# A change to a kernel

A Trainium2 kernel in raw Bass. Each change is traced through the code before it is run; then its result is given, and at the end why.

## The inputs

From the reference program:

~~~python
kernel_name = 'mk_audio_tower_d1_tok_audfeat256_r4_a49ae5'
~~~

The reference program's inputs, by name, type and shape:

~~~text
x: float32 [32, 4, 250]
L0_tok_W1: float32 [64, 4]
L0_tok_b1: float32 [64]
L0_tok_W2: float32 [64, 64]
L0_tok_b2: float32 [64]
L0_tok_W3: float32 [64, 4]
L0_tok_b3: float32 [64]
L0_tok_W4: float32 [64, 64]
L0_tok_b4: float32 [64]
L0_attn_e: float32 [4, 512, 64]
L0_attn_p: float32 [512, 64]
L0_attn_ln_scale: float32 [64]
L0_attn_W_q: float32 [8, 64, 64]
L0_attn_W_k: float32 [8, 64, 64]
L0_attn_W_v: float32 [8, 64, 64]
L0_attn_W_o: float32 [64, 512]
L0_attn_gamma: float32 [1, 8, 1, 1]
L0_ffn_gate_w: float32 [64, 16]
L0_ffn_gate_b: float32 [16]
L0_ffn_w1: float32 [16, 64, 128]
L0_ffn_b1: float32 [16, 128]
L0_ffn_w2: float32 [16, 128, 64]
L0_ffn_b2: float32 [16, 64]
L0_ffn_gamma: float32 [64]
L0_ffn_beta: float32 [64]
~~~

## The kernel

This version passes the check below. Parts that the changes do not touch are left out, as marked.

~~~python
from contextlib import ExitStack
import numpy as np
import concourse.bass as bass
from concourse import mybir
ALU = mybir.AluOpType
ACT = mybir.ActivationFunctionType
AX = mybir.AxisListType
F32 = mybir.dt.float32
F32R = mybir.dt.float32r
BF16 = mybir.dt.bfloat16
ds = bass.ds
B, D_IN, L = 32, 4, 250
D = 64
H = 8
E = 16
F = 128
G = 16
R = 128 // E
STEPS = 8
T = L // 2
PAIRS = B // 2
C = 2 * L
CH = 4
NCHUNK = PAIRS * CH
LANES = 4
ROUNDS = 2
LP = PAIRS // (ROUNDS * LANES)
EPS = 1e-5
BIG = 3.0e38
PARTS = 3
XROWS = PARTS * PARTS * D_IN
AROWS = XROWS + PARTS
HALF = 64
XK = HALF + AROWS
ONES2 = 1.0019378662109375
Q_ROW, ONE_ROW, K_ROW, S_ROWS = 64, 80, 96, 112
C_IDENT = 0
C_W1, C_W2, C_MS1, C_MS2 = 128, 129, 130, 131
C_IND = 132
C_II = C_IND + H
C_COLS = C_II + D
def constants():
# ... lines 43 to 53 left out
    c[:, C_II:C_II + D] = np.tile(np.eye(D), (2, 1))
# ... lines 55 to 58 left out
def build(nc, cst, xin, xparts, acws, w24, wqT, wkT, wvT, woT, wq, wk, gam, lns,
          gw, gb, w1, b1, w2, b2, fg, fb, out):
    with ExitStack() as ctx:
        def sb(name, shape, dt=F32):
            return ctx.enter_context(nc.sbuf_tensor(name, shape, dt))
        def sem(name):
            return ctx.enter_context(nc.semaphore(name))
        def f32(ap):
            return ap.bitcast(F32)
        bank = [ctx.enter_context(nc.psum_tensor(f"bank{i}", [128, 512], F32)) for i in range(8)]
# ... lines 69 to 72 left out
        gam_sb, lns_sb = sb("gam_sb", [128, H]), sb("lns_sb", [T, D])
        gw_sb, gb_sb = sb("gw_sb", [D, E]), sb("gb_sb", [T, E])
        b1_sb, nb1 = sb("b1_sb", [128, G]), sb("nb1", [128, G])
        w1_sb, w2_sb = sb("w1_sb", [128, G, 128]), sb("w2_sb", [128, G, D])
# ... lines 77 to 96 left out
        qkw = sb("qkw", [T, CH, S_ROWS])
        lg = sb("lg", [T, 8, CH, E])
        top = sb("top", [T, 12, CH])
        desc = sb("desc", [T, E])
        wtok = sb("wtok", [T, CH, E, R])
# ... lines 102 to 106 left out
        def phase(*tensors):
            with ExitStack() as scope:
                return [[scope.enter_context(nc.sbuf_tensor(f"{name}{j}", shape, dt)) for j in range(n)]
                        for name, n, shape, dt in tensors]
# ... lines 111 to 153 left out
        b_y, b_f, b_half, b_res = sem("b_y"), sem("b_f"), sem("b_half"), sem("b_res")
        c_ln, c_hn, c_xt, c_s1, c_lg, c_gate, c_e, c_wt, c_wbs = (
            sem(n) for n in ("c_ln", "c_hn", "c_xt", "c_s1", "c_lg", "c_gate", "c_e", "c_wt", "c_wbs"))
        c_up, c_relu, c_gated, c_gatep, c_dn = (sem(n) for n in ("c_up", "c_relu", "c_gated", "c_gatep", "c_dn"))
        c_inv, c_yz, c_yl, c_yh, c_y, c_f, c_yt, c_fin, c_gres, c_pout, c_out, c_half = (
            sem(n) for n in ("c_inv", "c_yz", "c_yl", "c_yh", "c_y", "c_f", "c_yt", "c_fin", "c_gres", "c_pout", "c_out", "c_half"))
        def full(t):
            return t[tuple(slice(None) for _ in t.shape)]
        def gate_count(p, n):
            first = min(n, 13) + max(0, n - 16)
            return n if p == 0 else GATE + (p - 1) * (GATE - 3) + first
        def wait(eng, s, value):
            if not (isinstance(value, int) and value <= 0):
                eng.wait_ge(s, value)
        W_LOADS = [(wqv_sb[0:64, :, :], wqT), (wko_sb[0:64, :, :], wkT),
                   (wqv_sb[64:128, :, :], wvT), (wko_sb[64:128, :, :], woT)]
        S_LOADS = [(c_sb, cst), (acws_sb, acws)]
        A_LOADS = [(w24_sb, w24), (gam_sb, gam)]
        B_LOADS = [(wraw[:, 0, :], wq), (wraw[:, 1, :], wk), (lns_sb, lns), (gw_sb, gw), (gb_sb, gb),
                   (w1_sb, w1), (b1_sb, b1), (w2_sb, w2), (b2raw, b2), (fg_sb, fg), (fb_sb, fb)]
        def steps(step, first):
            for p in range(first, PAIRS + 2):
                step(p, p % 2, 0 <= p - 2, 0 <= p - 1 < PAIRS, p < PAIRS, p + 1 < PAIRS)
        def first_step(p):
            return p == 1
        def lane_step(t):
            return t % LANES, t // LANES
        def units_at(t):
            return [(k, s) for k, (at, s) in enumerate(FIRST_UNITS) if at == t]
        def lane_out(j):
            return bank[2 * j + 1][0:T, :].rearrange("p (c a d) -> p a c d", c=CH, a=2)
        def tokens_a(j, i):
            return h_all[:, 2 * LANES * CH * i:2 * LANES * CH * (i + 1), :]\
                .rearrange("p (a k c) d -> p a k c d", a=2, k=LANES)[:, :, j, :, :]
        def is_g(k):
            return k >= 8 and k % 2 == 0
        def score_bank(n):
            return bank[(6, 5, 7)[n % 3]]
        def unit_bank(k):
            return bank[2 + UNIT_BANKS[UNIT_ORDER.index(k)]]
        def ev_count(p, k):
            return 16 * p + (k if p == 0 else UNIT_ORDER.index(k)) + 1
        def units(v):
            return UNIT_ORDER[slice(0, 0) if v == 0 else slice(3 * (v - 1), 3 * v) if v < 3 else slice(2 * v, 2 * v + 2)]
        def valid(q):
            return 0 <= q < PAIRS
        def wait_read(eng, q, g):
            n_act = sum(k <= g for k in ACT_GROUPS)
            if g in ACT_GROUPS:
                wait(eng, c_relu, len(ACT_GROUPS) * q + n_act)
            else:
                wait(eng, c_gated, (G - len(ACT_GROUPS)) * q + g + 1 - n_act)
        def wait_gated(eng, q, g):
            if g in ACT_GROUPS:
                wait(eng, c_gatep, len(ACT_GROUPS) * q + sum(k <= g for k in ACT_GROUPS))
            else:
                wait_read(eng, q, g)
        def up_bank(g):
            return bank[4 + g % 4]
        def replicate(eng, dst, half, rev, p0, n, s, d0):
            cols = slice(p0 * C, (p0 + n) * C)
            src = xparts[rev, :, :].rearrange("p (d c) -> (p d) c", d=D_IN)[:, cols]
            eng.dma_start(dst[half:half + XROWS, d0 * C:(d0 + n) * C],
                          src.unsqueeze(1).to_broadcast([PARTS * D_IN, PARTS, n * C])).then_inc(s, 16)
        def replicas(eng, i, halves):
            for half in halves:
                replicate(eng, xa, half, 1 if half else 0, 2 * LANES * i, 2 * LANES, a_xa[i], 2 * LANES * i)
            for half in halves:
                replicate(eng, xw, half, 0 if half else 1, 2 * LANES * i + LANES, LANES, a_xw[i], LANES * i)
        def wait_scratch(eng):
            eng.wait_ge(a_scr, 16 * PARTS)
            eng.wait_ge(s_prepg, PREP_GX)
            eng.wait_ge(a_ones, 1)
        def spread_count(p):
            return 32 + 64 * p
        def wait_spread(eng, p, u):
            if u >= 2:
                eng.wait_ge(b_dup[u - 2], spread_count(p))
            elif p > 1:
                eng.wait_ge(b_dup[u + 2], spread_count(p - 1))
        def wait_low(eng, p, u):
            if u >= 2:
                eng.wait_ge(b_low[u - 2], 32 * p)
            elif p > 1:
                eng.wait_ge(b_low[u + 2], 32 * (p - 1))
        block = ctx.enter_context(nc.Block())
        @block.sync
        def _(sp):
# ... lines 242 to 247 left out
            for i in range(ROUNDS):
                replicas(sp, i, (0, HALF) if i else (0,))
                if i == 0:
                    for dst, src in B_LOADS:
                        sp.dma_start(full(dst), full(src)).then_inc(ld_b, 16)
            def spread(p, j, u):
                sp.wait_ge(b_ev, ev_count(p, 8 + 2 * u))
                wait(sp, b_sc, 16 * (p - 1))
                for a in range(2):
                    for rows in (slice(0, 64), slice(64, 128)):
                        sp.dma_start(f32(m1[j][rows, 2 * u + a, :]), f32(mtop[u % 2][64 * a:64 * a + 64, :]))\
                            .then_inc(b_dup[u], 16)
                sp.wait_ge(b_gl, 4 * p + u + 1)
                for a in range(2):
                    sp.dma_start(f32(m2[j][0:64, 2 * u + a, :]), f32(mlow[u % 2][64 * a:64 * a + 64, :]))\
                        .then_inc(b_low[u], 16)
            def duplicate(p, j, u):
                if p > 0:
                    spread(p, j, u)
                    return
                sp.wait_ge(b_ev, 16 * p + 9 + 2 * u)
                for a in range(2):
                    sp.dma_start(f32(m1[j][64 - 64 * a:128 - 64 * a, 2 * u + a, :]),
                                 f32(m1[j][64 * a:64 * a + 64, 2 * u + a, :])).then_inc(b_dup[u], 16)
            def step_b(p, j, old2, old, new, ln):
                if new:
                    duplicate(p, j, 0)
                    duplicate(p, j, 1)
                    sp.wait_ge(b_s2, p + 1)
                    wait(sp, b_sc, 16 * (p - 1))
                    for k in range(2):
                        sp.dma_start(f32(m2[j][ONE_ROW + k:ONE_ROW + k + 1, :, :]),
                                     f32(s2[j][Q_ROW + k * H:Q_ROW + (k + 1) * H, :])).then_inc(b_row, 16)
                    duplicate(p, j, 2)
                    duplicate(p, j, 3)
            steps(step_b, 0)
            for i in range(PAIRS):
                if i < PAIRS - 1:
                    sp.wait_ge(c_pout, i + 1)
                else:
                    sp.wait_ge(c_last, 1)
                src = res if i < PAIRS - 1 else res_last
                sp.dma_start(out[ds(i * 2, 2), :, :].rearrange("b (k t) d -> t (b k) d", k=2), src[:, :, :])\
                    .then_inc(c_out, 16)
            sp.wait_ge(c_out, 16 * PAIRS)
        @block.gpsimd
        def _(gp):
            count = [0]
            def done(ins):
                count[0] += 1
                ins.then_inc(s_prepg, 1)
                gp.wait_ge(s_prepg, count[0])
# ... lines 300 to 316 left out
            done(gp.memset(qkw[:, :, ONE_ROW:ONE_ROW + 2], 1.0))
            done(gp.iota(lg[:, 7, 0, :].bitcast(mybir.dt.int32), [[-1, E]], base=E, channel_multiplier=0))
            done(gp.tensor_copy(desc[:, :], lg[:, 7, 0, :].bitcast(mybir.dt.int32)))
            gp.wait_ge(ld_s, 16 * len(S_LOADS))
            gp.wait_ge(ld_b, 16 * len(B_LOADS))
            for j in range(2):
                done(gp.tensor_copy(m2[j][K_ROW:S_ROWS, :, :],
                                    c_sb[K_ROW:S_ROWS, C_IND:C_IND + H].unsqueeze(2).to_broadcast([2 * H, H, C])))
            gp.wait_ge(s_prep, PREP_W)
            for q, src in ((0, 0), (1, 1), (2, 3)):
                done(gp.tensor_copy(wqku_hi[:, q, :], wraw[:, src, :]))
            done(gp.tensor_copy(wg_hi[:, :], wraw[:, 2, :]))
            for q, src in ((0, 0), (1, 1), (2, 3)):
                done(gp.tensor_tensor(wqku_lo[:, q, :], wraw[:, src, :], f32(wqku_hi[:, q, :]), ALU.subtract))
            done(gp.tensor_tensor(wg_lo[:, :], wraw[:, 2, :], f32(wg_hi[:, :]), ALU.subtract))
            done(gp.tensor_scalar(nb1[:, :], b1_sb[:, :], -1.0, None, ALU.mult))
            done(gp.tensor_copy(b1m[:, :], b1_sb[:, :]))
            for g in ACT_GROUPS:
                done(gp.memset(b1m[:, g:g + 1], 0.0))
            done(gp.tensor_tensor(b2p[:, :, :], w2_sb[:, :, :], b1m[:, :].unsqueeze(2).to_broadcast([128, G, D]), ALU.mult))
            for n in (8, 4, 2, 1):
                done(gp.tensor_tensor(b2p[:, 0:n, :], b2p[:, 0:n, :], b2p[:, n:2 * n, :], ALU.add))
            done(gp.tensor_scalar(b2f[:, :], b2raw[:, :], 1.0 / R, None, ALU.mult))
            done(gp.tensor_tensor(b2f[:, :], b2f[:, :], b2p[:, 0, :], ALU.add))
            assert count[0] == PREP_G
            lns4 = lns_sb[:, :].unsqueeze(1).unsqueeze(1).to_broadcast([T, CH, 2, D])
            gneg4 = gneg[0:T, :].unsqueeze(1).unsqueeze(1).to_broadcast([T, CH, 2, H])
            def wide(t):
                return t.unsqueeze(2).to_broadcast([T, CH, D])
            def centred(p, s_out):
                gp.tensor_tensor(hc[:, :, :], h_all[:, ds(p * CH, CH), :], wide(aggr[:, :, 0]), ALU.subtract)\
                    .then_inc(s_out, 1)
            def b_scales(p):
# ... lines 350 to 365 left out
            def b_tokens(p):
                gp.wait_ge(b_inv, 7 * p + 7)
                centred(p, b_hc)
                gp.wait_ge(b_hc, p + 1)
                gp.tensor_tensor(z[:, :, :], hc[:, :, :], wide(inv[:, 6, :]), ALU.mult).then_inc(b_z, 1)
                gp.wait_ge(b_z, p + 1)
                wait(gp, b_xt, p)
                gp.tensor_tensor(xn[:, :, :, :], z[:, :, :].unsqueeze(2).to_broadcast([T, CH, 2, D]),
                                 lns4, ALU.mult).then_inc(b_xn, 1)
            def step_b(p, j, old2, old, new, ln):
# ... lines 376 to 380 left out
                if new:
# ... lines 382 to 389 left out
                    gp.tensor_tensor(
                        qkw[:, :, Q_ROW:Q_ROW + 2 * H].rearrange("p c (a h) -> p c a h", a=2),
                        qk[:, :, 0, :].unsqueeze(2).to_broadcast([T, CH, 2, H]), gneg4, ALU.mult).then_inc(b_qkw, 1)
                    gp.tensor_tensor(
                        qkw[:, :, K_ROW:K_ROW + 2 * H].rearrange("p c (a h) -> p c a h", a=2),
                        qk[:, :, 1, :].unsqueeze(2).to_broadcast([T, CH, 2, H]), gneg4, ALU.mult).then_inc(b_qkw, 1)
                if ln:
                    if p == 0:
# ... lines 398 to 418 left out
            def gate_group(q, g):
                n = len(ACT_GROUPS) * q + ACT_GROUPS.index(g)
                gp.wait_ge(c_relu, n + 1)
                gp.wait_ge(c_wbs, q + 1)
                wait(gp, c_dn, 8 * q + g // 2 - 3)
                gp.tensor_tensor(gated[g % 8][:, :], relu_sb[n % 3][:, :], wb[q % 2][:, :], ALU.mult).then_inc(c_gatep, 1)
            def c_total(q):
                gp.wait_ge(c_yl, q + 1)
                gp.wait_ge(c_yh, q + 1)
                wait(gp, c_f, q)
                gp.tensor_tensor(y_moe[:, :], y_low[:, :], y_high[:, :], ALU.add).then_inc(c_y, 1)
            def c_result(q, n):
                if n == 0:
                    gp.wait_ge(c_yz, q + 1)
                    gp.tensor_tensor(yz[:, 1, :, :], yz[:, 0, :, :], fg_sb[:, :].unsqueeze(1).to_broadcast([T, CH, D]),
                                     ALU.mult).then_inc(c_gres, 1)
                else:
                    gp.wait_ge(c_gres, 2 * q + 1)
                    gp.tensor_tensor(yz[:, 2, :, :], yz[:, 1, :, :], fb_sb[:, :].unsqueeze(1).to_broadcast([T, CH, D]),
                                     ALU.add).then_inc(c_gres, 1)
                    gp.wait_ge(c_gres, 2 * q + 2)
# ... lines 440 to 442 left out
            def step_c(p):
                if p < PAIRS + 2:
                    c_scales(p + 1)
                if p == PAIRS:
                    gp.wait_ge(b_res, PAIRS)
                    gp.tensor_tensor(h_fb[:, :, :], h_all[:, (PAIRS - 1) * CH:PAIRS * CH, :],
                                     fb_sb[:, :].unsqueeze(1).to_broadcast([T, CH, D]), ALU.add).then_inc(c_hfb, 1)
                for n, g in enumerate(ACT_GROUPS):
                    if valid(p - 1):
# ... lines 452 to 461 left out
        def _(act):
            for dst, src in S_LOADS:
                act.dma_start(full(dst), full(src)).then_inc(ld_s, 16)
            for dst, src in W_LOADS:
                act.dma_start(full(dst), full(src)).then_inc(ld_w, 16)
            for dst, src in A_LOADS:
                act.dma_start(full(dst), full(src)).then_inc(ld_a, 16)
            act.wait_ge(a_table, 1)
            act.activation(spare2[:, :], spare[:, :], ACT.Relu)
            wait_scratch(act)
            replicas(act, 0, (HALF,))
            def evac(j, i, k):
                act.wait_ge(a_mm[j], i * STEPS + k + 1)
                ps = bank[2 * j][:, 0:C].rearrange("p (b l) -> p b l", b=2)
                if k < STEPS - 1:
                    act.activation(st_a[j][:, :, 1:L + 1], ps, ACT.Relu).then_inc(a_sa[j], 1)
                else:
                    wait(act, a_c[j], i)
                    act.activation(sh0[j][0:64, :, 1:L], ps[0:64, :, 0:L - 1], ACT.Relu)
                    act.activation(sh1[j][64:128, :, 0:L - 1], ps[64:128, :, L - 2::-1], ACT.Relu)\
                        .then_inc(a_sa[j], 1)
# ... lines 483 to 497 left out
            def round_b(p, j):
                act.wait_ge(b_xt, p + 1)
                wait(act, b_s1, p)
                act.activation(rnd1[:, :], bank[0][:, 0:C], ACT.Copy).then_inc(b_rnd, 1)
                wait(act, b_sc, 16 * (p - 1))
                act.activation(s2[j][0:64, :], bank[0][0:64, 0:C], ACT.Copy).then_inc(b_rnd, 1)
            def round_rows(p):
                act.wait_ge(b_qt, p + 1)
                wait(act, b_s2, p)
                act.activation(rnd2[64:S_ROWS, :], bank[0][64:S_ROWS, 0:C], ACT.Copy).then_inc(b_rnd2, 1)
            def unit(p, j, k, src):
                act.wait_ge(b_pj, ev_count(p, k))
                if is_g(k) and p > 0:
                    u = (k - 8) // 2
                    wait_spread(act, p, u)
                    act.wait_ge(b_gl, 4 * p + u - 1)
                    act.activation(mtop[u % 2][:, :], src[:, 0:C], ACT.Copy).then_inc(b_ev, 1)
                elif is_g(k):
                    for a in range(2):
                        last = act.activation(m1[j][64 * a:64 * a + 64, k - 8 + a, :],
                                              src[64 * a:64 * a + 64, 0:C], ACT.Copy)
                    last.then_inc(b_ev, 1)
                elif k < 8:
                    wait(act, b_sum, 8 * p + k - 1)
                    act.activation(sq[k % 2][:, :, :], src[0:T, :].rearrange("p (h d) -> p h d", h=H), ACT.Square)\
                        .then_inc(b_ev, 1)
                else:
                    wait(act, b_pv, 8 * (p - 1))
                    act.activation(u_sb[j][:, (k - 8) // 2, :], src[0:T, :], ACT.Copy).then_inc(b_ev, 1)
            def first_pair(t):
                if t == FIRST_TOKENS:
                    act.wait_ge(s_prepg, PREP_G)
                    act.wait_ge(b_xt, 1)
                    act.activation(rnd1[:, :], bank[0][:, 0:C], ACT.Copy).then_inc(b_rnd, 1)
                    act.wait_ge(b_rnd, 1)
                    act.activation(s2[0][0:64, :], f32(rnd1[0:64, :]), ACT.Copy).then_inc(b_rnd, 1)
                for k, s in units_at(t):
                    unit(0, 0, k, bank[2 * lane_step(s)[0]])
                if t == FIRST_ROWS:
                    round_rows(0)
# ... lines 538 to 540 left out
            def evac_y(p, b):
                act.wait_ge(b_pv, 8 * p + 4 * b + 4)
                wait(act, b_f, p)
                act.activation(y_att[b][:, :], bank[1][:, 0:L], ACT.Copy).then_inc(b_y, 1)
            def step_b(p, j, old2, old, new, ln):
                def exps(v, c):
                    n = 2 * v + c
                    n += 16 * (p - 1)
                    act.wait_ge(b_sc, n + 1)
                    wait(act, b_pv, 8 * (p - 1) + v + 1 - PROBS)
                    act.activation(prob[(8 * (p - 1) + v) % PROBS][:, :, c, :], score_bank(n)[0:T, 0:C].rearrange("p (h l) -> p h l", h=2),
                                   ACT.Exp).then_inc(b_exp, 1)
# ... lines 553 to 572 left out
            def start_c(v):
                if v == 0:
                    normed(0)
                if v == 1:
                    tokens_c(0)
                if v == 5:
                    gate_weights(0)
                if v == 6:
                    normed(1)
                if v == 7:
                    tokens_c(1)
                    token_weights(0)
            def step_b_tail(p, j, old2, old, new, ln):
                if p == PAIRS + 1:
                    evac_y(p - 2, 1)
                else:
                    step_b(p, j, old2, old, new, ln)
            def tokens_c(q):
                act.wait_ge(c_xt, q + 1)
                if q < 2:
                    act.wait_ge(b_dup[q + 2], spread_count(PAIRS - 1))
                act.activation(cs1[q % 3][:, :], bank[2][:, 0:C], ACT.Copy).then_inc(c_s1, 1)
            def normed(q):
                act.wait_ge(c_inv, 3 * q + 3)
                wait(act, c_xt, q)
                wait(act, c_half, q - 3)
                for c in range(CH):
                    last = act.activation(cxn[q % 4][:, c, :, :], h_all[:, q * CH + c, :].unsqueeze(1).to_broadcast([T, 2, D]),
                                          ACT.Identity, bias=cnb[:, 0, c:c + 1], scale=cinv[:, 0, c:c + 1])
                last.then_inc(c_hn, 1)
            def result(q):
                act.wait_ge(c_inv, 3 * (q + 4) + 3)
                wait(act, c_gres, 2 * q - 1)
                for c in range(CH):
                    last = act.activation(yz[:, 0, c, :], yt[:, c, :], ACT.Identity, bias=cnb[:, 1, c:c + 1],
                                          scale=cinv[:, 1, c:c + 1])
                last.then_inc(c_yz, 1)
            def gate_weights(p):
                act.wait_ge(c_gate, gate_count(p, GATE_D))
                if p == 0:
                    act.activation(top[:, 7, :], top[:, 6, :], ACT.Exp).then_inc(c_e, 1)
                else:
                    act.activation(top[:, 9, :], top[:, 6, :], ACT.Sigmoid, scale=-1.0)
                    act.activation(top[:, 10, :], top[:, 6, :], ACT.Sigmoid).then_inc(c_e, 1)
            def token_weights(p):
                act.wait_ge(c_wt, p + 1)
                wait(act, c_gated, (G - len(ACT_GROUPS)) * (p - 1))
                wait(act, c_gatep, len(ACT_GROUPS) * (p - 1))
                act.activation(wb[p % 2][:, :], bank[3][:, 0:C], ACT.Copy).then_inc(c_wbs, 1)
            def slot_c(p, v):
                q = p - 1
                if v == 3 and valid(p - 2):
                    act.wait_ge(c_dn, 8 * (p - 2) + 8)
                    wait(act, c_y, p - 2)
                    act.activation(y_low[:, :], bank[0][:, 0:C], ACT.Copy).then_inc(c_yl, 1)
                    if p - 2 < PAIRS - 1:
                        act.activation(y_high[:, :], bank[1][:, 0:C], ACT.Copy).then_inc(c_yh, 1)
                if v == 4 and valid(p):
                    gate_weights(p)
                for g in (2 * v, 2 * v + 1):
                    if valid(q) and g in ACT_GROUPS:
                        n = len(ACT_GROUPS) * q + ACT_GROUPS.index(g)
                        act.wait_ge(c_up, 8 * q + v + 1)
                        wait(act, c_gatep, n - 2)
                        act.activation(relu_sb[n % 3][:, :], up_bank(g)[:, 0:C], ACT.Relu, bias=b1_sb[:, g:g + 1])\
                            .then_inc(c_relu, 1)
                if v == 1 and valid(p + 1):
                    normed(p + 1)
                if v == 5 and 0 <= p - 3 < PAIRS - 1:
                    result(p - 3)
                if v == 3 and valid(p + 1):
                    tokens_c(p + 1)
                if v == 6 and valid(p):
                    token_weights(p)
# ... lines 647 to 651 left out
        def _(dve):
            count = [0]
            def done(ins):
                count[0] += 1
                ins.then_inc(s_prep, 1)
                dve.wait_ge(s_prep, count[0])
# ... lines 658 to 661 left out
            dve.wait_ge(a_split, 1)
            dve.tensor_tensor(x_res[:, :, :], x_in[:, :, :], x_part[:, :, 0, :], ALU.subtract).then_inc(a_split, 1)
            dve.wait_ge(a_split, 2)
            dve.tensor_copy(x_part[:, :, 1, :], x_res[:, :, :]).then_inc(a_split, 1)
            dve.wait_ge(a_split, 3)
            dve.tensor_tensor(x_part[:, :, 2, :], x_res[:, :, :], x_part[:, :, 1, :], ALU.subtract).then_inc(a_split, 1)
            dve.wait_ge(ld_s, 16 * len(S_LOADS))
            dve.tensor_tensor(awt[:, 0, 0, :], acws_sb[0:XK, 0, :], acws_sb[0:XK, 1, :], ALU.add)
# ... lines 670 to 677 left out
            def weights():
                dve.wait_ge(ld_a, 16 * len(A_LOADS))
                dve.tensor_scalar(g2[:, :], gam_sb[:, :], 2.0, None, ALU.mult)
                dve.tensor_scalar(gneg[:, :], gam_sb[:, :], -1.0, None, ALU.mult)
                done(dve.tensor_scalar(cap_lo[:, :], gam_sb[:, :], 0.0, None, ALU.is_lt))
                done(dve.tensor_scalar(cap_hi[:, :], cap_lo[:, :], BIG, 1.0, ALU.mult, ALU.add))
                dve.wait_ge(s_wprod, 1)
                dve.tensor_tensor(wraw[:, 2, :].rearrange("p (h d) -> p h d", h=H),
                                  bank[6][:, :].rearrange("p (h d) -> p h d", h=H),
                                  g2[:, :].unsqueeze(2).to_broadcast([128, H, D]), ALU.mult)
                done(dve.tensor_copy(wraw[:, 3, :], bank[7][:, :]))
                assert count[0] == PREP_W
            def evac(j, i, k):
                dve.wait_ge(a_mm[j], i * STEPS + k + 1)
                ps = bank[2 * j + 1][:, 0:C].rearrange("p (b l) -> p b l", b=2)
                if k < STEPS - 1:
                    dve.tensor_scalar(st_b[j][:, :, 1:L + 1], ps, 0.0, None, ALU.max).then_inc(a_sb[j], 1)
                else:
                    wait(dve, a_c[j], i)
                    dve.tensor_scalar(sh1[j][0:64, :, 1:L], ps[0:64, :, 0:L - 1], 0.0, None, ALU.max)
                    dve.tensor_scalar(sh0[j][64:128, :, 0:L - 1], ps[64:128, :, L - 2::-1], 0.0, None, ALU.max)\
                        .then_inc(a_sb[j], 1)
            def body_a(i):
# ... lines 701 to 705 left out
                for j in range(1, LANES, 2):
                    dve.wait_ge(a_c[j], i + 1)
                    wait(dve, a_t[j], i)
                    dve.tensor_scalar(miu[j][:, :], bank[2 * j][:, 0:C], 0.0, None, ALU.max).then_inc(a_miu[j], 1)
                for j in range(0, LANES, 2):
                    dve.wait_ge(a_t[j], i + 1)
                    dve.tensor_copy(tokens_a(j, i), lane_out(j)).then_inc(a_h[j], 1)
            def norm(p, s_ln):
                norm_stats(p, s_ln)
                norm_aggr(p, s_ln)
            def norm_stats(p, s_ln):
                for c in range(CH):
                    last = dve.bn_stats(stats[:, c, :], h_all[:, ds(p * CH + c, 1), :])
                last.then_inc(s_ln, 1)
            def norm_aggr(p, s_ln):
                dve.wait_ge(s_ln, 2 * p + 1)
                wait(dve, b_xn if s_ln is b_ln else c_hn, p)
                dve.memset(spare[:, :], 0.0)
                for c in range(CH):
                    last = dve.bn_aggr(aggr[:, c, :], stats[:, c, :])
                last.then_inc(s_ln, 1)
            def stack_b(p, j):
                dve.wait_ge(b_rnd, 2 * p + (2 if p else 1))
                wait(dve, b_sc, 16 * (p - 1))
                dve.scalar_tensor_tensor(s1[j][:, :], f32(rnd1[:, :]), c_sb[:, C_MS1:C_MS1 + 1],
                                         bank[0][:, 0:C], ALU.mult, ALU.add).then_inc(b_s1, 1)
            def stack_rows(p, j):
                dve.wait_ge(b_rnd2, p + 1)
                dve.scalar_tensor_tensor(s2[j][64:S_ROWS, :], f32(rnd2[64:S_ROWS, :]),
                                         c_sb[64:S_ROWS, C_MS2:C_MS2 + 1], bank[0][64:S_ROWS, 0:C],
                                         ALU.mult, ALU.add).then_inc(b_s2, 1)
            def square_sum(p, n):
                if n == 0:
                    wait(dve, b_qkw, 2 * p)
                dve.wait_ge(b_sum, 8 * p + n + 1)
                dve.tensor_reduce(qk[:, n // 2, n % 2, :], sq2[n % 2][:, :, :], AX.X, ALU.add).then_inc(b_red, 1)
            def low_part(p, j, k, src):
                dve.wait_ge(b_ev, ev_count(p, k))
                if p > 0:
                    u = (k - 8) // 2
                    wait_low(dve, p, u)
                    dve.tensor_tensor(mlow[u % 2][:, :], src[:, 0:C], f32(mtop[u % 2][:, :]), ALU.subtract)\
                        .then_inc(b_gl, 1)
                    return
                for a in range(2):
                    rows, h = slice(64 * a, 64 * a + 64), k - 8 + a
                    last = dve.tensor_tensor(m2[j][0:64, h, :], src[rows, 0:C], f32(m1[j][rows, h, :]), ALU.subtract)
                last.then_inc(b_gl, 1)
            def first_pair(t):
# ... lines 755 to 780 left out
            def residual(p, k):
                rows = h_all[:, ds(p * CH, CH), :]
                part = bank[0][0:T, :].rearrange("p (c a d) -> p c a d", c=CH, a=2)[:, :, k, :]
                if k == 0:
                    dve.wait_ge(b_f, p + 1)
                    dve.tensor_tensor(z2[:, :, :], part, rows, ALU.add).then_inc(b_half, 1)
                else:
                    dve.wait_ge(b_half, p + 1)
                    dve.tensor_tensor(rows, part, z2[:, :, :], ALU.add).then_inc(b_res, 1)
            def step_b(p, j, old2, old, new, ln):
                def caps(v, hh):
                    h = (2 * v + hh) % H
                    dve.wait_ge(b_exp, 16 * (p - 1) + 2 * v + 2)
                    part = prob[(8 * (p - 1) + v) % PROBS][:, hh, :, :]
                    dve.tensor_scalar(part, part, cap_hi[0:T, h:h + 1], cap_lo[0:T, h:h + 1], ALU.min, ALU.max)\
                        .then_inc(b_cap, 1)
                def unit(k):
                    if 2 <= k < 8:
                        square_sum(p, k - 2)
                    if is_g(k):
                        low_part(p, j, k, unit_bank(k))
# ... lines 802 to 829 left out
            def start_c(v):
                if v >= 2:
                    for g in (2 * v - 4, 2 * v - 3):
                        group_c(0, g)
            def c_stats(q):
                for c in range(CH):
                    last = dve.bn_stats(stats[:, c, :], h_all[:, q * CH + c, :])
                last.then_inc(c_ln, 1)
            def c_aggr(q):
                dve.wait_ge(c_ln, 2 * q + 1)
                wait(dve, c_inv, 3 * q)
                for c in range(CH):
                    last = dve.bn_aggr(cagg[:, 0, c, :], stats[:, c, :])
                last.then_inc(c_ln, 1)
            def step_b_tail(p, j, old2, old, new, ln):
                if p == PAIRS + 1:
                    pass
                else:
                    step_b(p, j, old2, old, new, ln)
            def gate_step(p, n):
                def done(ins):
                    ins.then_inc(c_gate, 1)
                def wide(t):
                    return t.unsqueeze(2).to_broadcast([T, CH, E])
                dsc = desc[:, :].unsqueeze(1).to_broadcast([T, CH, E])
                if n == 0:
                    dve.wait_ge(c_lg, p + 1)
                else:
                    dve.wait_ge(c_gate, gate_count(p, n - 1 if n == GATE_D else n))
                if n == 0:
                    parts = bank[3][0:T, 0:CH * E].rearrange("p (c e) -> p c e", c=CH)
                    done(dve.tensor_tensor(lg[:, 0, :, :], parts, gb_sb[:, :].unsqueeze(1).to_broadcast([T, CH, E]),
                                           ALU.add))
                k, src = (0, lg[:, 0, :, :]) if n < 7 else (1, lg[:, 3, :, :])
                if n in (1, 7):
                    done(dve.tensor_reduce(top[:, 2 * k, :], src, AX.X, ALU.max))
                if n in (2, 9):
                    done(dve.tensor_tensor(lg[:, 1, :, :], src, wide(top[:, 2 * k, :]), ALU.is_equal))
                if n in (3, 10):
                    done(dve.tensor_tensor(lg[:, 5, :, :], lg[:, 1, :, :], dsc, ALU.mult))
                if n in (4, 11):
                    done(dve.tensor_reduce(top[:, 2 * k + 1, :], lg[:, 5, :, :], AX.X, ALU.max))
                if n in (5, 12):
                    done(dve.tensor_tensor(lg[:, 2 + 2 * k, :, :], lg[:, 5, :, :], wide(top[:, 2 * k + 1, :]),
                                           ALU.is_equal))
                if n == 6:
                    done(dve.scalar_tensor_tensor(lg[:, 3, :, :], lg[:, 2, :, :], -BIG, lg[:, 0, :, :],
                                                  ALU.mult, ALU.add))
                if n == 8:
                    done(dve.tensor_tensor(top[:, 6, :], top[:, 2, :], top[:, 0, :], ALU.subtract))
                if n == (13 if p == 0 else 16):
                    dve.wait_ge(c_e, p + 1)
                if n == 13:
                    done(dve.tensor_scalar(top[:, 8, :], top[:, 7, :], 1.0, None, ALU.add))
                if n == 14:
                    done(dve.reciprocal(top[:, 9, :], top[:, 8, :]))
                if n == 15:
                    done(dve.tensor_tensor(top[:, 10, :], top[:, 9, :], top[:, 7, :], ALU.mult))
                if n == 16:
                    dve.tensor_tensor(lg[:, 5, :, :], lg[:, 2, :, :], wide(top[:, 9, :]), ALU.mult)
                    done(dve.tensor_tensor(lg[:, 6, :, :], lg[:, 4, :, :], wide(top[:, 10, :]), ALU.mult))
                if n == 17:
                    wait(dve, c_wt, p)
                    first, second = (lg[:, k, :, :].unsqueeze(3).to_broadcast([T, CH, E, R]) for k in (5, 6))
                    done(dve.tensor_tensor(wtok[:, :, :, :], first, second, ALU.add))
            def fused(q, g):
                dve.wait_ge(c_up, 8 * q + g // 2 + 1)
                dve.wait_ge(c_wbs, q + 1)
                wait(dve, c_dn, 8 * q + g // 2 - 3)
                dve.scalar_tensor_tensor(gated[g % 8][:, :], up_bank(g)[:, 0:C], nb1[:, g:g + 1], wb[q % 2][:, :],
                                         ALU.max, ALU.mult).then_inc(c_gated, 1)
            def with_input(q, k):
                part = bank[2][0:T, :].rearrange("p (c a d) -> p c a d", c=CH, a=2)[:, :, k, :]
                if k == 0:
                    dve.wait_ge(c_f, q + 1)
                    dve.wait_ge(c_hn, q + 1)
                    dve.tensor_tensor(yh[:, :, :], part, cxn[q % 4][:, :, 0, :], ALU.add).then_inc(c_half, 1)
                else:
                    dve.wait_ge(c_half, q + 1)
                    wait(dve, c_yz, q)
                    dve.tensor_tensor(yt[:, :, :], part, yh[:, :, :], ALU.add).then_inc(c_yt, 1)
            def result(q):
                dve.wait_ge(c_yt, q + 1)
                wait(dve, c_inv, 3 * (q + 4))
                for c in range(CH):
                    last = dve.bn_stats(stats2[:, c, :], yt[:, c, :])
                last.then_inc(c_fin, 1)
                dve.wait_ge(c_fin, 2 * q + 1)
                for c in range(CH):
                    last = dve.bn_aggr(cagg[:, 1, c, :], stats2[:, c, :])
                last.then_inc(c_fin, 1)
            def last_sum(q):
                dve.wait_ge(c_yl, q + 1)
                dve.wait_ge(c_dn, 8 * q + 8)
                dve.wait_ge(c_f, q)
                dve.tensor_tensor(y_moe[:, :], bank[1][:, 0:C], y_low[:, :], ALU.add).then_inc(c_y, 1)
            def last_result(q):
                dve.wait_ge(c_fin, 2 * q + 2)
                for c in range(CH):
                    last = dve.scalar_tensor_tensor(y_fg[:, c, :], yt[:, c, :], cagg[:, 1, c, 0:1], fg_sb[:, :],
                                                    ALU.subtract, ALU.mult)
                last.then_inc(c_yfg, 1)
                dve.wait_ge(c_yfg, 1)
# ... lines 933 to 940 left out
            GATE_AT = {2: (0,), 3: (1, 2, 3), 4: (4, 5, 6), 5: (7, 8, 9), 6: (10, 11), 7: (12, 16), 8: (17,)}
# ... lines 942 to 972 left out
        def _(pe):
# ... lines 974 to 983 left out
            def xterms(j, i, k):
                p0 = (2 * i * LANES + j) * C
                p1, q = p0 + LANES * C, (i * LANES + j) * C
                lo, hi = slice(0, AROWS), slice(HALF, XK)
                a, b = bank[2 * j], bank[2 * j + 1]
                x1 = xw[:, q:q + C] if k % 2 else xa[:, p1:p1 + C]
                pe.matmul(a[0:64, 0:C], acw[lo, 0, :], xa[lo, p0:p0 + C], start=True, stop=k == 0)
                pe.matmul(b[64:128, 0:C], acw[hi, 0, :], xa[hi, p0:p0 + C], start=True, stop=k == 0)
                pe.matmul(a[64:128, 0:C], acw[lo, 0, :], x1[lo, :], start=True, stop=k == 0)
                return pe.matmul(b[0:64, 0:C], acw[hi, 0, :], x1[hi, :], start=True, stop=k == 0)
            def states(j):
                lo, hi = slice(0, 64), slice(64, 128)
                for src, cols in ((st_a[j], lo), (st_b[j], hi)):
                    for rows, dst in ((lo, bank[2 * j]), (hi, bank[2 * j + 1])):
                        last = pe.matmul(dst[cols, 0:C].rearrange("p (b l) -> p b l", b=2), w24_sb[rows, 0, :],
                                         src[rows, :, 0:L], start=False, stop=True)
                return last
            def bank_free(j, i, k):
                held = (k - 1) * LANES + j
                if i == ROUNDS - 1 and held == FIRST_TOKENS - 1:
                    pe.wait_ge(b_s1, 1)
                if i == ROUNDS - 1 and held == FIRST_ROWS - 1:
                    pe.wait_ge(b_s2, 1)
                for n, (t, s) in enumerate(FIRST_UNITS):
                    if i == ROUNDS - 1 and s == held:
                        if is_g(n):
                            pe.wait_ge(b_gl, (n - 8) // 2 + 1)
                        else:
                            pe.wait_ge(b_ev, n + 1)
# ... lines 1013 to 1057 left out
            def tokens_b(p):
                pe.wait_ge(b_xn, p + 1)
                wait(pe, b_s2, p)
                for c in range(CH):
                    last = pe.transpose(bank[0][:, c * T:(c + 1) * T],
                                        xn[:, c, :, :].rearrange("p a d -> p (a d)"), ident[0:T, 0:T])
                last.then_inc(b_xt, 1)
            def rows_b(p):
                pe.wait_ge(b_qkw, 2 * p + 2)
                wait(pe, b_res, p - 1)
                for c in range(CH):
                    last = pe.transpose(bank[0][0:S_ROWS, c * T:(c + 1) * T], qkw[:, c, :], ident[0:T, 0:T])
                last.then_inc(b_qt, 1)
            def project(j, k, dst):
                c, q = (k // 2, k % 2) if k < 8 else ((k - 8) // 2, 2)
                for hi_lo, first in ((0, True), (1, False)):
                    if not is_g(k):
                        w = (wqku_hi, wqku_lo)[hi_lo]
                        last = pe.matmul(dst[0:T, :], s1[j][:, c * T:(c + 1) * T], w[:, q, :],
                                         start=first, stop=not first)
                    else:
                        w = (wg_hi, wg_lo)[hi_lo]
                        last = pe.matmul(dst[:, 0:C], w[:, (k - 8) * 64:(k - 6) * 64],
                                         s1[j][:, :], start=first, stop=not first)
                last.then_inc(b_pj, 1)
            def first_pair(t):
                def emptied(s):
                    lane, step = lane_step(s)
                    pe.wait_ge(a_sa[lane], (ROUNDS - 1) * STEPS + step + 1)
                    return lane
# ... lines 1088 to 1114 left out
            def fold_b(p):
                pe.wait_ge(b_y, 2 * p + 2)
                for c in range(CH):
                    last = pe.transpose(bank[0][0:T, c * 128:(c + 1) * 128],
                                        y_att[c // 2][:, (c % 2) * T:(c % 2 + 1) * T], ident)
                last.then_inc(b_f, 1)
# ... lines 1121 to 1187 left out
            def start_c(v):
                if v == 1:
                    pe.wait_ge(b_ev, 16 * PAIRS)
                    pe.wait_ge(b_gl, 4 * PAIRS)
                    tokens_c(0)
                if v == 2:
                    logits(0)
                if v == 7:
                    tokens_c(1)
                    weights_c(0)
            def step_b_tail(p, j, old2, old, new, ln):
                if p == PAIRS + 1:
                    for n in (6, 7):
                        for hh in range(2):
                            products(p - 2, n, j, hh)
                else:
                    step_b(p, j, old2, old, new, ln)
            LO, HI = slice(0, 64), slice(64, 128)
            def up(q, v):
                if v == 0:
                    pe.wait_ge(c_s1, q + 1)
                for g in (2 * v, 2 * v + 1):
                    wait_read(pe, *((q, g - 4) if g >= 4 else (q - 1, g + 12)))
                for cols in (LO, HI):
                    for g, rows in ((2 * v, LO), (2 * v + 1, HI)):
                        last = pe.matmul(up_bank(g)[cols, 0:C], w1_sb[rows, g, cols], cs1[q % 3][rows, :],
                                         start=True, stop=True)
                last.then_inc(c_up, 1)
            def extra(q):
                pe.wait_ge(c_wbs, q + 1)
                for cols, part in ((LO, slice(0, L)), (HI, slice(L, C))):
                    for rows, y in ((LO, bank[0]), (HI, bank[1])):
                        pe.matmul(y[cols, part], b2f[rows, :], wb[q % 2][rows, part], start=False, stop=False,
                                  skip_group_check=True)
            def down(q, v):
                if v == 0 and q == 0:
                    pe.wait_ge(b_res, PAIRS)
                for g in (2 * v, 2 * v + 1):
                    wait_gated(pe, q, g)
                for rows, y, copied in ((LO, bank[0], c_yl), (HI, bank[1], c_yh)):
                    if v == 0:
                        wait(pe, copied, q)
                    for g, cols in ((2 * v, LO), (2 * v + 1, HI)):
                        last = pe.matmul(y[cols, 0:C], w2_sb[rows, g, :], gated[g % 8][rows, :],
                                         start=v == 0, stop=v == 7, skip_group_check=True)
                last.then_inc(c_dn, 1)
            def logits(p):
                pe.wait_ge(c_s1, p + 1)
                wait(pe, c_wbs, p)
                for c in range(CH):
                    for lo, hi in ((0, 64), (64, T)):
                        last = pe.matmul(bank[3][lo:hi, c * E:(c + 1) * E], cs1[p % 3][LO, c * T + lo:c * T + hi],
                                         gw_sb[:, :], start=True, stop=True)
                last.then_inc(c_lg, 1)
            def tokens_c(q):
                pe.wait_ge(c_hn, q + 1)
                wait(pe, c_yt, q - 3)
                for c in range(CH):
                    last = pe.transpose(bank[2][:, c * T:(c + 1) * T],
                                        cxn[q % 4][:, c, :, :].rearrange("p a d -> p (a d)"), ident[0:T, 0:T])
                last.then_inc(c_xt, 1)
            def weights_c(p):
                pe.wait_ge(c_gate, gate_count(p, GATE))
                wait(pe, c_wbs, p)
                for c in range(CH):
                    last = pe.transpose(bank[3][:, c * T:(c + 1) * T],
                                        wtok[:, c, :, :].rearrange("p e r -> p (e r)"), ident[0:T, 0:T])
                last.then_inc(c_wt, 1)
            def fold_c(q):
                pe.wait_ge(c_y, q + 1)
                pe.wait_ge(c_s1, min(q + 4, PAIRS))
                for c in range(CH):
                    last = pe.transpose(bank[2][0:T, c * 128:(c + 1) * 128], y_moe[:, c * T:(c + 1) * T], ident)
                last.then_inc(c_f, 1)
# ... lines 1262 to 1286 left out
SPLIT = (1, 3, 4)
FIRST_NORM, FIRST_TOKENS, FIRST_ROWS, SECOND_NORM, THIRD_NORM = 0, 9, 21, 17, 27
FIRST_UNITS = ((11, 9), (11, 10), (13, 11), (13, 12), (15, 13), (15, 14), (17, 15), (17, 16),
               (18, 17), (19, 18), (20, 19), (22, 21), (23, 22), (24, 23), (25, 24), (26, 25))
UNIT_ORDER = (8, 0, 1, 2, 10, 3, 4, 5, 6, 7, 9, 12, 11, 14, 13, 15)
UNIT_BANKS = (0, 1, 2, 1, 0, 2, 1, 2, 0, 1, 2, 0, 1, 2, 1, 0)
PREP_A = 5
PREP_W = 8
PREP_GX = 1
PREP_GA = PREP_GX + 6 * LANES
PREP_G = PREP_GA + 36
GATE_D = 9
PROBS = 6
ACT_GROUPS = (1, 4, 6, 9, 12, 14)
GATE = 18
def kernel(**inputs):
    import concourse.bacc as bacc
    from concourse.bass_utils import run_bass_kernel_spmd
    def a(name):
        return np.asarray(inputs[name])
    def rows(x, n):
        return np.broadcast_to(x[None], (n,) + x.shape)
    def stacked(w, bias, halves):
        o = np.zeros((128, D), np.float32)
        for r in range(halves):
            if w is not None:
                o[r * HALF:r * HALF + XROWS] = np.tile(np.repeat(w.T, PARTS, axis=0), (PARTS, 1))
            o[r * HALF + XROWS:r * HALF + AROWS] = bias
        return o
# ... lines 1316 to 1321 left out
    arrays = {
# ... lines 1323 to 1326 left out
        "w24": np.stack([np.tile(W2T, (2, 1)), np.tile(W4T, (2, 1))], axis=1),
# ... lines 1328 to 1331 left out
        "wq": np.tile(w_q.transpose(1, 0, 2).reshape(D, H * D), (2, 1)),
        "wk": np.tile(w_k.transpose(1, 0, 2).reshape(D, H * D), (2, 1)),
# ... lines 1334 to 1337 left out
        "w1": np.tile(w1.transpose(1, 2, 0, 3).reshape(D, G, 128), (2, 1, 1)),
# ... lines 1339 to 1346 left out
    for name, v in arrays.items():
        v = np.ascontiguousarray(v)
        ins[f"in_{name}"] = v
        args[name] = nc.dram_tensor(f"in_{name}", v.shape, mybir.dt.from_np(v.dtype), kind="ExternalInput").ap()
    out = nc.dram_tensor("out", (B, L, D), F32, kind="ExternalOutput").ap()
    xparts = nc.dram_tensor("xparts", (2, PARTS, D_IN * B * L), BF16, kind="Internal").ap()
# ... lines 1353 to 1356 left out
~~~

## The check

Each version is built for the chip and then run in the instruction-level simulator with its race detector on. The run must end, and the outputs must be finite and agree with the reference within bounds. A version can fail by a data race, a semaphore race, a deadlock, NaN or inf, wrong values, a read of memory that it has not written, or a refusal by the build. The simulator fills memory that was never written with NaN and refuses most reads of bytes that still belong to an earlier tile. The race detector takes semaphore waits and drains, with what follows from them, as order. Queue order serves between TensorE's matmuls and transposes, except in the row-tile case below; on another engine it does not order a compute instruction's write after an earlier compute instruction's read, whatever the distance. It also counts as data races, when nothing orders them, two engines on one PSUM bank and 32-partition quadrant, reads included; two matmuls from different row tiles of one tiling mode into one bank and quadrant; and two Pool instructions in which different Q7 cores both read or both write the same 16 partitions, the cores being counted from each operand's start partition. A wait on an engine's compute instruction covers its earlier compute instructions. Most reads of SBUF or PSUM bytes last written under another tensor's name are refused, padding included.

## Change 1, to the kernel above

~~~diff
--- before.py
+++ after.py
@@ -187,6 +187,12 @@
                 .rearrange("p (a k c) d -> p a k c d", a=2, k=LANES)[:, :, j, :, :]
         def is_g(k):
             return k >= 8 and k % 2 == 0
+        def gate_ps(k):
+            slot = {0: 0, 1: 1, 3: 1, 5: 2}[k]
+            return bank[3][0:T, (slot + 1) * CH * E:(slot + 2) * CH * E].rearrange("p (c e) -> p c e", c=CH)
+        def weight_ps(k):
+            at = 4 * CH * E + (k - 9) * CH
+            return bank[3][0:T, at:at + CH]
         def score_bank(n):
             return bank[(6, 5, 7)[n % 3]]
         def unit_bank(k):
@@ -612,8 +618,8 @@
                 if p == 0:
                     act.activation(top[:, 7, :], top[:, 6, :], ACT.Exp).then_inc(c_e, 1)
                 else:
-                    act.activation(top[:, 9, :], top[:, 6, :], ACT.Sigmoid, scale=-1.0)
-                    act.activation(top[:, 10, :], top[:, 6, :], ACT.Sigmoid).then_inc(c_e, 1)
+                    act.activation(weight_ps(9), top[:, 6, :], ACT.Sigmoid, scale=-1.0)
+                    act.activation(weight_ps(10), top[:, 6, :], ACT.Sigmoid).then_inc(c_e, 1)
             def token_weights(p):
                 act.wait_ge(c_wt, p + 1)
                 wait(act, c_gated, (G - len(ACT_GROUPS)) * (p - 1))
@@ -858,22 +864,22 @@
                     dve.wait_ge(c_gate, gate_count(p, n - 1 if n == GATE_D else n))
                 if n == 0:
                     parts = bank[3][0:T, 0:CH * E].rearrange("p (c e) -> p c e", c=CH)
-                    done(dve.tensor_tensor(lg[:, 0, :, :], parts, gb_sb[:, :].unsqueeze(1).to_broadcast([T, CH, E]),
+                    done(dve.tensor_tensor(gate_ps(0), parts, gb_sb[:, :].unsqueeze(1).to_broadcast([T, CH, E]),
                                            ALU.add))
-                k, src = (0, lg[:, 0, :, :]) if n < 7 else (1, lg[:, 3, :, :])
+                k, src = (0, gate_ps(0)) if n < 7 else (1, gate_ps(3))
                 if n in (1, 7):
                     done(dve.tensor_reduce(top[:, 2 * k, :], src, AX.X, ALU.max))
                 if n in (2, 9):
-                    done(dve.tensor_tensor(lg[:, 1, :, :], src, wide(top[:, 2 * k, :]), ALU.is_equal))
+                    done(dve.tensor_tensor(gate_ps(1), src, wide(top[:, 2 * k, :]), ALU.is_equal))
                 if n in (3, 10):
-                    done(dve.tensor_tensor(lg[:, 5, :, :], lg[:, 1, :, :], dsc, ALU.mult))
+                    done(dve.tensor_tensor(gate_ps(5), gate_ps(1), dsc, ALU.mult))
                 if n in (4, 11):
-                    done(dve.tensor_reduce(top[:, 2 * k + 1, :], lg[:, 5, :, :], AX.X, ALU.max))
+                    done(dve.tensor_reduce(top[:, 2 * k + 1, :], gate_ps(5), AX.X, ALU.max))
                 if n in (5, 12):
-                    done(dve.tensor_tensor(lg[:, 2 + 2 * k, :, :], lg[:, 5, :, :], wide(top[:, 2 * k + 1, :]),
+                    done(dve.tensor_tensor(lg[:, 2 + 2 * k, :, :], gate_ps(5), wide(top[:, 2 * k + 1, :]),
                                            ALU.is_equal))
                 if n == 6:
-                    done(dve.scalar_tensor_tensor(lg[:, 3, :, :], lg[:, 2, :, :], -BIG, lg[:, 0, :, :],
+                    done(dve.scalar_tensor_tensor(gate_ps(3), lg[:, 2, :, :], -BIG, gate_ps(0),
                                                   ALU.mult, ALU.add))
                 if n == 8:
                     done(dve.tensor_tensor(top[:, 6, :], top[:, 2, :], top[:, 0, :], ALU.subtract))
@@ -882,15 +888,15 @@
                 if n == 13:
                     done(dve.tensor_scalar(top[:, 8, :], top[:, 7, :], 1.0, None, ALU.add))
                 if n == 14:
-                    done(dve.reciprocal(top[:, 9, :], top[:, 8, :]))
+                    done(dve.reciprocal(weight_ps(9), top[:, 8, :]))
                 if n == 15:
-                    done(dve.tensor_tensor(top[:, 10, :], top[:, 9, :], top[:, 7, :], ALU.mult))
+                    done(dve.tensor_tensor(weight_ps(10), weight_ps(9), top[:, 7, :], ALU.mult))
                 if n == 16:
-                    dve.tensor_tensor(lg[:, 5, :, :], lg[:, 2, :, :], wide(top[:, 9, :]), ALU.mult)
-                    done(dve.tensor_tensor(lg[:, 6, :, :], lg[:, 4, :, :], wide(top[:, 10, :]), ALU.mult))
+                    dve.tensor_tensor(gate_ps(5), lg[:, 2, :, :], wide(weight_ps(9)), ALU.mult)
+                    done(dve.tensor_tensor(lg[:, 6, :, :], lg[:, 4, :, :], wide(weight_ps(10)), ALU.mult))
                 if n == 17:
                     wait(dve, c_wt, p)
-                    first, second = (lg[:, k, :, :].unsqueeze(3).to_broadcast([T, CH, E, R]) for k in (5, 6))
+                    first, second = (t.unsqueeze(3).to_broadcast([T, CH, E, R]) for t in (gate_ps(5), lg[:, 6, :, :]))
                     done(dve.tensor_tensor(wtok[:, :, :, :], first, second, ALU.add))
             def fused(q, g):
                 dve.wait_ge(c_up, 8 * q + g // 2 + 1)
~~~

### Trace

1. The diff, hunk by hunk.
 - Helpers: `gate_ps(k)` gives PSUM bank 3, partitions 0..124, 64 fp32 columns. k=0 is 64..127, k=1 and k=3 are 128..191, and k=5 is 192..255. `weight_ps(9)` is columns 256..259 and `weight_ps(10)` is 260..263.
 - ScalarE `gate_weights`, p > 0: the two Sigmoid outputs go from `top[:, 9]` and `top[:, 10]` to bank 3.
 - VectorE `gate_step`, n = 0..7 and 9..12: `lg` slots 0, 1, 3 and 5 become bank 3 areas. `lg` slots 2, 4 and 6 stay in SBUF.
 - VectorE n = 14, 15: `weight_ps` replaces `top[:, 9/10]`.
 - VectorE n = 16, 17: `weight_ps` and `gate_ps(5)` are read, and `gate_ps(5)` is written. No semaphore or wait changes.

2. Helper bounds. CH = 4 and E = 16, so CH*E = 64. The largest column is 4*64 + 4 + 4 = 264, below 512, all inside one 2 KiB bank. Logits occupy columns 0..63, so no area overlaps `parts`. The dtype is fp32, and the Trainium skill (PSUM) allows 4-byte writes from VectorE and ScalarE. Bounds close.

3. Does any VectorE instruction take two PSUM tensor inputs? The Trainium skill (PSUM) says the second would be read as zeros.
 - n=0: `parts` with `gb_sb`.
 - n=2/9: `src` with `top`.
 - n=3/10: `gate_ps(1)` with `desc`.
 - n=5/12: `gate_ps(5)` with `top`.
 - n=6: `lg[:, 2]` with `gate_ps(0)`.
 - n=15: `weight_ps(9)` with `top[:, 7]`.
 - n=16: `lg[:, 2]` with `weight_ps(9)`, then `lg[:, 4]` with `weight_ps(10)`.
 - n=17: `gate_ps(5)` with `lg[:, 6]`.
 There is one PSUM input each time, and every operand starts at partition 0.

4. Does the sharing of k=1 and k=3 destroy live data? n=2 writes slot 1 and n=3 reads it into `gate_ps(5)`. n=6 then writes `gate_ps(3)` over it, and n=7 reduces that. n=9 reads `gate_ps(3)` and writes `gate_ps(1)` in place, elementwise at equal addresses. n=10 reads the result. Nobody reads `gate_ps(3)` after n=9, and each step waits `c_gate` for its predecessor. Values stay right.

5. Who writes each area before its first read? `gate_ps(0)` is written by n=0 and `gate_ps(1)` by n=2. `gate_ps(5)` is written by n=3. `weight_ps(9)` comes from n=14 for p=0 and from ScalarE for p > 0, where n=16 has `dve.wait_ge(c_e, p + 1)`. Since `weights_c` of the pair before overwrites columns 0..499, a value must not be needed across pairs; none is. `lg[:, 7, 0, :]`, used for `desc`, is untouched.

6. TensorE against the new areas. `logits(p)` has `wait(pe, c_wbs, p)`, so it follows the ScalarE copy of bank 3 for pair p-1. n=0 waits `c_lg >= p + 1`, so VectorE starts in bank 3 after the logits. `weights_c(p)` waits `gate_count(p, 18)`. For p=0 that is 18, and for p=1 it is 18 + 0*15 + (13 + 2) = 33, the increment of n=17. The transposes therefore follow every gate step. Matmuls with `start=True` clear bits, not data, and nothing accumulates onto the gate areas. TensorE closes.

7. Phase B also uses bank 3, through `unit_bank` (banks 2, 3, 4). `start_c(1)` on TensorE waits `b_ev` 16*PAIRS and `b_gl` 4*PAIRS before `tokens_c(0)`, and `logits(0)` is later on that queue. `c_lg` carries that on to VectorE. Closed for the first pair.

8. ScalarE against VectorE in bank 3, pair 0. `gate_weights(0)` writes `top[:, 7]` from `top[:, 6]`, both SBUF. Its only bank 3 access is `token_weights(0)`, behind `c_wt >= 1`, which is behind all 18 gate steps. No meeting.

9. The same for pair 1. `gate_weights(1)` waits `c_gate >= gate_count(1, 9)` = 18 + 0 + 9 = 27, met by the increment of n=8. It then writes `weight_ps(9)` and `weight_ps(10)` in bank 3, partitions 0..124, all four quadrants. Is VectorE out of bank 3 by then? Step n=9 has `gate_count(p, n - 1 if n == GATE_D else n)`, so it waits `gate_count(1, 8)` = 26 only. It then reads `gate_ps(3)` and writes `gate_ps(1)`, both in bank 3. Nothing holds it behind `c_e`.

10. Do later steps wait for ScalarE? n=10 waits for 28, n=11 for 29 and n=12 for 30, all `c_gate` values met by VectorE itself. The first wait on `c_e` is `if n == (13 if p == 0 else 16): dve.wait_ge(c_e, p + 1)`. So n=9, 10, 11 and 12 all touch bank 3 with no order against the two Sigmoid writes.

11. Could the reverse order exist, with ScalarE behind n=12? Its wait is for 27, while n=9..12 bring `c_gate` to 28..31. The operand `top[:, 6]` is ready after n=8. `GATE_AT` puts 7, 8 and 9 in one entry and 10, 11 in the next. `slot_c` calls `gate_weights(p)` at v == 4, followed for g = 8, 9 by a Relu of its own; the waits printed before `gate_weights` concern `c_dn`, `c_y` and earlier groups, none tied to n=9 or later. The body of `group_c` is left out, but any wait there that put n=9 after `c_e` would have to be unseen; the `c_e` wait at n=16 is the printed one.

12. Does it matter that the columns differ (256..263 against 128..255)? The Trainium skill (PSUM) puts the collision at bank and quadrant, whatever the address, for VectorE and ScalarE pairs too. The old outputs `top[:, 9]` and `top[:, 10]` lay in SBUF, where disjoint bytes were enough. The overlap was therefore harmless before and is a conflict now. It recurs for p = 2 to 15.

13. Weighing. Values, bounds, operand legality, first writers and TensorE order close. Counts are unchanged, so no deadlock arises. The remaining fault is the Sigmoid writes into bank 3, unordered with gate steps 9 to 12 from pair 1 on. It needs no particular schedule, since no wait in either direction separates them. The forecast is a data race by PSUM bank conflict.

Verdict before the run: it fails with a data race (chance of passing: 4 in 100).

### Result

The version failed with a data race.

~~~text
PsumBankConflict: PSUM bank conflict (core 0): Activation WRITE(bank3) and the earlier DVE WRITE(bank3) both use PSUM bank 3, partitions 0-31, and nothing orders them: the earlier instruction is DVE instruction #815 and engine Activation is only synchronized with DVE instructions through #814.
Prior Instruction I-6600 : DVE TensorTensor wait:S[c_gate]>=26 out=[dt.float32@bank3_set+128:[[512, 125], [1, 64]]] in=[dt.float32@bank3_set+128:[[512, 125], [1, 64]], dt.float32@top_set+8:[[48, 125], [1, 4], [0, 16]]] op=AluOpType.is_equal  update:S[c_gate]++1
Current Instruction I-4362 : ACT Activation wait:S[c_gate]>=27 out=[dt.float32@bank3_set+256:[[512, 125], [1, 4]]] in=[dt.float32@top_set+24:[[48, 125], [1, 4]], 0, -1, 0] func=ActivationFunctionType.Sigmoid 
Prior Instruction Traceback:
  File
~~~

## Trying a fix

Step 9 found it: ACT I-4362 (`c_gate` 27, offset 256, scale -1) is pair 1's first Sigmoid; DVE I-6600 (`c_gate` 26, offset 128) is n=9. A repair needs both Sigmoid outputs outside bank 3; waiting for n=12 would hold later Relus and risk deadlock.

~~~diff
--- before.py
+++ after.py
@@ -619,6 +619,6 @@
                     act.activation(top[:, 7, :], top[:, 6, :], ACT.Exp).then_inc(c_e, 1)
                 else:
-                    act.activation(weight_ps(9), top[:, 6, :], ACT.Sigmoid, scale=-1.0)
-                    act.activation(weight_ps(10), top[:, 6, :], ACT.Sigmoid).then_inc(c_e, 1)
+                    act.activation(top[:, 9, :], top[:, 6, :], ACT.Sigmoid, scale=-1.0)
+                    act.activation(top[:, 10, :], top[:, 6, :], ACT.Sigmoid).then_inc(c_e, 1)
             def token_weights(p):
                 act.wait_ge(c_wt, p + 1)
@@ -893,6 +893,7 @@
                     done(dve.tensor_tensor(weight_ps(10), weight_ps(9), top[:, 7, :], ALU.mult))
                 if n == 16:
-                    dve.tensor_tensor(gate_ps(5), lg[:, 2, :, :], wide(weight_ps(9)), ALU.mult)
-                    done(dve.tensor_tensor(lg[:, 6, :, :], lg[:, 4, :, :], wide(weight_ps(10)), ALU.mult))
+                    w_first, w_second = (weight_ps(k) if p == 0 else top[:, k, :] for k in (9, 10))
+                    dve.tensor_tensor(gate_ps(5), lg[:, 2, :, :], wide(w_first), ALU.mult)
+                    done(dve.tensor_tensor(lg[:, 6, :, :], lg[:, 4, :, :], wide(w_second), ALU.mult))
                 if n == 17:
                     wait(dve, c_wt, p)
~~~

From pair 1 on, ScalarE writes only `top` before `c_e`, and n=16 reads it there after that wait. Pair 0 still uses `weight_ps`, written by VectorE. ScalarE's remaining bank 3 access in this phase, `token_weights`, follows n=17 through `c_wt` and precedes the next logits through `c_wbs`. No count or allocation changes. The remaining risk is a second bank 3 user in left-out lines, which looks small. Chance of passing: 92 in 100.

The patched version passed the check.

The run confirms that with both Sigmoid outputs back in `top` no conflict remains and the values hold; the patched version was not run on a chip. The patch cures the fault and gives up PSUM weights for pairs 1 to 15. "A repair needs both Sigmoid outputs outside bank 3" is too strong: order behind n=12 would also separate the accesses. The deadlock risk named there rests partly on left-out lines and was not tested.

## Why change 1 failed

The deciding rule is the one from the PSUM page that step 12 uses: two engines conflict per bank and quadrant, even at disjoint columns. Before the change, `top` and the `lg` slots lay in SBUF, where disjoint bytes sufficed.

A chip would be exposed too (not run). Both instructions become ready around the end of n=8, and the page reports a hardware collision error, with colliding ScalarE or VectorE writes mostly dropped and reads corrupted.

The trace in hindsight. The forecast was right, for the real cause. Steps 9 and 10 decided it.

Four details are false. Step 2 says "The largest column is 4*64 + 4 + 4 = 264"; the last column is 263, and 264 is the exclusive bound. Step 11 says "for g = 8, 9 by a Relu"; `ACT_GROUPS` holds 9 but not 8, so only g=9 has one. Step 4 says "each step waits `c_gate` for its predecessor"; n=9 does not, since its 26 in pair 1 is the increment of n=7, as step 9 goes on to use. The values stay right, because n=9 needs only the results of n=6 and n=7. Step 11 says that the waits printed before `gate_weights` concern `c_dn`, `c_y` and earlier groups; `normed` at v == 1 and `tokens_c` at v == 3 also wait, on `c_inv`, `c_xt` and `c_half` among others. None of the four touches the verdict.

Step 11 left a doubt about unseen lines of `group_c`. The first result settles it for n=9: nothing orders the Sigmoid write and the compare. The failing run stopped at that pair, so it does not show the conflicts with n=10 to 12 or their recurrence for p = 2 to 15. The patched version takes the Sigmoid outputs out of bank 3 for all those pairs and passes, which also bears out the trace's finding that the other moved areas are sound.

To carry over. When an operand, read or written, moves from SBUF into a PSUM bank that another engine uses, find the waits that order the two engines' accesses to each shared quadrant, since disjoint columns give no protection within a bank and quadrant. Check in particular the steps between the increment that the other engine waits for and the wait for that engine's result, as n=9 to 12 are here.
